# Expert stage of the ViT tower: separate scatter-index buffers, changed waits on reloading the place ring, and a new TensorE step order with expert loads as steps of their own

A Trainium2 kernel in raw Bass, reviewed for correctness before it was run.

## The reference

~~~python
import numpy as np
import jax
import jax.numpy as jnp
def _softmax(x, axis=-1):
    return jax.nn.softmax(x, axis=axis)
def _gelu(x):
    return jax.nn.gelu(x, approximate=True)
def _silu(x):
    return jax.nn.silu(x)
def _sigmoid(x):
    return jax.nn.sigmoid(x)
def _layernorm(x, axis=-1, eps=1e-05):
    m = jnp.mean(x, axis=axis, keepdims=True)
    v = jnp.var(x, axis=axis, keepdims=True)
    return (x - m) / jnp.sqrt(v + eps)
def _scatter_add(tgt, idx, src, axis=0):
    return tgt.at[idx].add(src)
def _segment_sum(src, seg, n):
    return jax.ops.segment_sum(src, seg, n)
kernel_name = 'mk_vit_tower_cls_d1_tok_img512_r4_1a79b3'
def setup_inputs(seed: int=0):
    np.random.seed(seed)
    _w = jnp.asarray
    def _rec_inputs():
        import jax
        import jax.numpy as jnp
        _rk = jax.random.key(seed)
        x = -0.000178447 + 0.99995 * jax.random.normal(jax.random.fold_in(_rk, 1), (128, 3, 176, 208), jnp.float32)
        cls_tok = 0.02 * jax.random.normal(jax.random.fold_in(_rk, 5), (1, 1, 128), jnp.float32)
        return (x, cls_tok)
    x, cls_tok = _rec_inputs()
    def _L0_tok_setup():
        import jax, jax.numpy as jnp
        import numpy as np
        P1, P2, C = (16, 16, 3)
        PW, PH = (176 // P1, 208 // P2)
        key = jax.random.key(seed)
        k1, k2, k3, k4, k5 = jax.random.split(key, 5)
        B, D = (64, 128)
        patch_dim = P1 * P2 * C
        return {'x': jax.random.normal(k1, (B, C, PW * P1, PH * P2), dtype=jnp.float32), 'W': jax.random.normal(k2, (D, patch_dim), dtype=jnp.float32) * 0.02, 'b': jax.random.normal(k3, (D,), dtype=jnp.float32) * 0.02, 'cls_token': jax.random.uniform(k4, (1, 1, D), dtype=jnp.float32), 'pos_emb': jax.random.normal(k5, (1, PW * PH + 1, 1), dtype=jnp.float32)}
    _L0_tok_all = _L0_tok_setup()
    _L0_tok_in = {k: v for k, v in _L0_tok_all.items() if k in ('W', 'b', 'cls_token', 'pos_emb')}
    del _L0_tok_all
    def _L0_attn_setup():
        import jax, jax.numpy as jnp
        import numpy as np
        N_LAYERS = 2
        D = 128
        N = 16
        O = 128
        B = 4
        L = 512
        LN_EPS = 1e-05
        def _combine(e1, e2):
            a1, u1 = e1
            a2, u2 = e2
            return (a1 * a2, a2 * u1 + u2)
        key = jax.random.key(seed)
        ks = jax.random.split(key, 10)
        s = D ** (-0.5)
        inp = {'x': jax.random.normal(ks[0], (B, L, D), jnp.float32), 'A_log': jax.random.normal(ks[1], (N_LAYERS, D, N), jnp.float32) * 0.5, 'W_B': jax.random.normal(ks[2], (N_LAYERS, D, N), jnp.float32) * s, 'b_B': jnp.zeros((N_LAYERS, N), jnp.float32), 'W_C': jax.random.normal(ks[3], (N_LAYERS, D, N), jnp.float32) * s, 'b_C': jnp.zeros((N_LAYERS, N), jnp.float32), 'W_dt': jax.random.normal(ks[4], (N_LAYERS, D, D), jnp.float32) * s, 'b_dt': jnp.zeros((N_LAYERS, D), jnp.float32), 'D_skip': jnp.ones((N_LAYERS, D), jnp.float32), 'W_mix': jax.random.normal(ks[5], (N_LAYERS, D, D), jnp.float32) * s, 'b_mix': jnp.zeros((N_LAYERS, D), jnp.float32), 'ln_g': jnp.ones((N_LAYERS, D), jnp.float32), 'ln_b': jnp.zeros((N_LAYERS, D), jnp.float32), 'W_dec': jax.random.normal(ks[6], (D, O), jnp.float32) * s, 'b_dec': jnp.zeros((O,), jnp.float32)}
        return inp
    _L0_attn_all = _L0_attn_setup()
    _L0_attn_in = {k: v for k, v in _L0_attn_all.items() if k in ('A_log', 'W_B', 'b_B', 'W_C', 'b_C', 'W_dt', 'b_dt', 'D_skip', 'W_mix', 'b_mix', 'ln_g', 'ln_b', 'W_dec', 'b_dec')}
    del _L0_attn_all
    def _L0_ffn_setup():
        import jax, jax.numpy as jnp
        import numpy as np
        B, S, D, H, E = (4, 512, 128, 8, 8)
        FF = 4 * D
        HD = D // H
        EPS = 1e-05
        def _layernorm(x, g, b):
            mu = jnp.mean(x, axis=-1, keepdims=True)
            var = jnp.mean((x - mu) ** 2, axis=-1, keepdims=True)
            return (x - mu) * jax.lax.rsqrt(var + EPS) * g + b
        key = jax.random.key(seed)
        ks = jax.random.split(key, 16)
        s = 0.02
        return {'x': jax.random.normal(ks[0], (B, S, D), dtype=jnp.float32), 'ln1_g': jnp.ones((D,), jnp.float32), 'ln1_b': jnp.zeros((D,), jnp.float32), 'Wq': jax.random.normal(ks[1], (D, D), jnp.float32) * s, 'bq': jnp.zeros((D,), jnp.float32), 'Wk': jax.random.normal(ks[2], (D, D), jnp.float32) * s, 'bk': jnp.zeros((D,), jnp.float32), 'Wv': jax.random.normal(ks[3], (D, D), jnp.float32) * s, 'bv': jnp.zeros((D,), jnp.float32), 'Wo': jax.random.normal(ks[4], (D, D), jnp.float32) * s, 'bo': jnp.zeros((D,), jnp.float32), 'gate_W': jax.random.normal(ks[5], (D, E), jnp.float32) * s, 'gate_b': jnp.zeros((E,), jnp.float32), 'W1': jax.random.normal(ks[6], (E, D, FF), jnp.float32) * s, 'b1': jnp.zeros((E, FF), jnp.float32), 'W2': jax.random.normal(ks[7], (E, FF, D), jnp.float32) * s, 'b2': jnp.zeros((E, D), jnp.float32)}
    _L0_ffn_all = _L0_ffn_setup()
    _L0_ffn_in = {k: v for k, v in _L0_ffn_all.items() if k in ('ln1_g', 'ln1_b', 'Wq', 'bq', 'Wk', 'bk', 'Wv', 'bv', 'Wo', 'bo', 'gate_W', 'gate_b', 'W1', 'b1', 'W2', 'b2')}
    del _L0_ffn_all
    return {'x': x, 'cls_tok': cls_tok, 'L0_tok_W': _L0_tok_in['W'], 'L0_tok_b': _L0_tok_in['b'], 'L0_tok_cls_token': _L0_tok_in['cls_token'], 'L0_tok_pos_emb': _L0_tok_in['pos_emb'], 'L0_attn_A_log': _L0_attn_in['A_log'], 'L0_attn_W_B': _L0_attn_in['W_B'], 'L0_attn_b_B': _L0_attn_in['b_B'], 'L0_attn_W_C': _L0_attn_in['W_C'], 'L0_attn_b_C': _L0_attn_in['b_C'], 'L0_attn_W_dt': _L0_attn_in['W_dt'], 'L0_attn_b_dt': _L0_attn_in['b_dt'], 'L0_attn_D_skip': _L0_attn_in['D_skip'], 'L0_attn_W_mix': _L0_attn_in['W_mix'], 'L0_attn_b_mix': _L0_attn_in['b_mix'], 'L0_attn_ln_g': _L0_attn_in['ln_g'], 'L0_attn_ln_b': _L0_attn_in['ln_b'], 'L0_attn_W_dec': _L0_attn_in['W_dec'], 'L0_attn_b_dec': _L0_attn_in['b_dec'], 'L0_ffn_ln1_g': _L0_ffn_in['ln1_g'], 'L0_ffn_ln1_b': _L0_ffn_in['ln1_b'], 'L0_ffn_Wq': _L0_ffn_in['Wq'], 'L0_ffn_bq': _L0_ffn_in['bq'], 'L0_ffn_Wk': _L0_ffn_in['Wk'], 'L0_ffn_bk': _L0_ffn_in['bk'], 'L0_ffn_Wv': _L0_ffn_in['Wv'], 'L0_ffn_bv': _L0_ffn_in['bv'], 'L0_ffn_Wo': _L0_ffn_in['Wo'], 'L0_ffn_bo': _L0_ffn_in['bo'], 'L0_ffn_gate_W': _L0_ffn_in['gate_W'], 'L0_ffn_gate_b': _L0_ffn_in['gate_b'], 'L0_ffn_W1': _L0_ffn_in['W1'], 'L0_ffn_b1': _L0_ffn_in['b1'], 'L0_ffn_W2': _L0_ffn_in['W2'], 'L0_ffn_b2': _L0_ffn_in['b2']}
def reference(x, cls_tok, L0_tok_W, L0_tok_b, L0_tok_cls_token, L0_tok_pos_emb, L0_attn_A_log, L0_attn_W_B, L0_attn_b_B, L0_attn_W_C, L0_attn_b_C, L0_attn_W_dt, L0_attn_b_dt, L0_attn_D_skip, L0_attn_W_mix, L0_attn_b_mix, L0_attn_ln_g, L0_attn_ln_b, L0_attn_W_dec, L0_attn_b_dec, L0_ffn_ln1_g, L0_ffn_ln1_b, L0_ffn_Wq, L0_ffn_bq, L0_ffn_Wk, L0_ffn_bk, L0_ffn_Wv, L0_ffn_bv, L0_ffn_Wo, L0_ffn_bo, L0_ffn_gate_W, L0_ffn_gate_b, L0_ffn_W1, L0_ffn_b1, L0_ffn_W2, L0_ffn_b2):
    import jax
    import jax.numpy as jnp
    def _L0_tok_ref(x, W, b, cls_token, pos_emb):
        import jax, jax.numpy as jnp
        import numpy as np
        P1, P2, C = (16, 16, 3)
        PW, PH = (176 // P1, 208 // P2)
        B = x.shape[0]
        patches = x.reshape(B, C, PW, P1, PH, P2)
        patches = patches.transpose(0, 2, 4, 3, 5, 1).reshape(B, PW * PH, P1 * P2 * C)
        proj = jnp.einsum('bnp,dp->bnd', patches, W) + b
        cls = jnp.broadcast_to(cls_token, (B, 1, cls_token.shape[-1]))
        out = jnp.concatenate([cls, proj], axis=1) + pos_emb
        return out
    def _L0_attn_ref(x, A_log, W_B, b_B, W_C, b_C, W_dt, b_dt, D_skip, W_mix, b_mix, ln_g, ln_b, W_dec, b_dec):
        import jax, jax.numpy as jnp
        import numpy as np
        N_LAYERS = 2
        D = 128
        N = 16
        O = 128
        B = 4
        L = 512
        LN_EPS = 1e-05
        def _combine(e1, e2):
            a1, u1 = e1
            a2, u2 = e2
            return (a1 * a2, a2 * u1 + u2)
        h_in = x
        for i in range(N_LAYERS):
            A = -jnp.exp(A_log[i])
            Bm = h_in @ W_B[i] + b_B[i]
            Cm = h_in @ W_C[i] + b_C[i]
            dt = jax.nn.softplus(h_in @ W_dt[i] + b_dt[i])
            a = jnp.exp(dt[..., None] * A)
            u = (dt * h_in)[..., None] * Bm[:, :, None, :]
            _, h = jax.lax.associative_scan(_combine, (a, u), axis=1)
            y = jnp.einsum('bln,bldn->bld', Cm, h) + D_skip[i] * h_in
            y = jax.nn.gelu(y, approximate=False)
            y = y @ W_mix[i] + b_mix[i]
            mu = jnp.mean(y, axis=-1, keepdims=True)
            var = jnp.var(y, axis=-1, keepdims=True)
            y = (y - mu) / jnp.sqrt(var + LN_EPS) * ln_g[i] + ln_b[i]
            h_in = h_in + y
        return h_in @ W_dec + b_dec
    def _L0_ffn_ref(x, ln1_g, ln1_b, Wq, bq, Wk, bk, Wv, bv, Wo, bo, gate_W, gate_b, W1, b1, W2, b2):
        import jax, jax.numpy as jnp
        import numpy as np
        B, S, D, H, E = (4, 512, 128, 8, 8)
        FF = 4 * D
        HD = D // H
        EPS = 1e-05
        def _layernorm(x, g, b):
            mu = jnp.mean(x, axis=-1, keepdims=True)
            var = jnp.mean((x - mu) ** 2, axis=-1, keepdims=True)
            return (x - mu) * jax.lax.rsqrt(var + EPS) * g + b
        b, s, d = x.shape
        q = (x @ Wq + bq).reshape(b, s, H, HD)
        k = (x @ Wk + bk).reshape(b, s, H, HD)
        v = (x @ Wv + bv).reshape(b, s, H, HD)
        scores = jnp.einsum('bqhd,bkhd->bhqk', q, k) / jnp.sqrt(jnp.float32(HD))
        attn = jax.nn.softmax(scores, axis=-1)
        o = jnp.einsum('bhqk,bkhd->bqhd', attn, v).reshape(b, s, d) @ Wo + bo
        h = _layernorm(x + o, ln1_g, ln1_b)
        t = h.reshape(b * s, d)
        probs = jax.nn.softmax(t @ gate_W + gate_b, axis=-1)
        idx = jnp.argmax(probs, axis=-1)
        gw = jnp.max(probs, axis=-1)
        hid = jax.nn.gelu(jnp.einsum('nd,edf->enf', t, W1) + b1[:, None, :])
        out_all = jnp.einsum('enf,efd->end', hid, W2) + b2[:, None, :]
        onehot = jax.nn.one_hot(idx, E, dtype=t.dtype)
        out = jnp.einsum('ne,end->nd', onehot, out_all)
        out = out * gw[:, None]
        return out.reshape(b, s, d)
    h = _L0_tok_ref(x, L0_tok_W, L0_tok_b, L0_tok_cls_token, L0_tok_pos_emb)
    h = jnp.concatenate([jnp.broadcast_to(cls_tok, (h.shape[0], 1, h.shape[2])), h], axis=1)
    h = h + _L0_attn_ref(_layernorm(h, axis=-1), L0_attn_A_log, L0_attn_W_B, L0_attn_b_B, L0_attn_W_C, L0_attn_b_C, L0_attn_W_dt, L0_attn_b_dt, L0_attn_D_skip, L0_attn_W_mix, L0_attn_b_mix, L0_attn_ln_g, L0_attn_ln_b, L0_attn_W_dec, L0_attn_b_dec)
    h = h + _L0_ffn_ref(_layernorm(h, axis=-1), L0_ffn_ln1_g, L0_ffn_ln1_b, L0_ffn_Wq, L0_ffn_bq, L0_ffn_Wk, L0_ffn_bk, L0_ffn_Wv, L0_ffn_bv, L0_ffn_Wo, L0_ffn_bo, L0_ffn_gate_W, L0_ffn_gate_b, L0_ffn_W1, L0_ffn_b1, L0_ffn_W2, L0_ffn_b2)
    return h
_drawn_inputs = setup_inputs
def setup_inputs(seed=0):
    import zlib
    import numpy as np
    out = dict(_drawn_inputs(seed))
    spreads = {'L0_attn_b_B': (0.0, 0.1),
     'L0_attn_b_C': (0.0, 0.1),
     'L0_attn_b_dt': (0.0, 0.1),
     'L0_attn_D_skip': (1.0, 0.2),
     'L0_attn_b_mix': (0.0, 0.1),
     'L0_attn_ln_g': (1.0, 0.2),
     'L0_attn_ln_b': (0.0, 0.1),
     'L0_attn_b_dec': (0.0, 0.1),
     'L0_ffn_ln1_g': (1.0, 0.6),
     'L0_ffn_ln1_b': (0.0, 0.8),
     'L0_ffn_bq': (0.0, 0.8),
     'L0_ffn_bk': (0.0, 0.8),
     'L0_ffn_bv': (0.0, 0.8),
     'L0_ffn_bo': (0.0, 0.8),
     'L0_ffn_gate_b': (0.0, 0.8),
     'L0_ffn_b1': (0.0, 0.8),
     'L0_ffn_b2': (0.0, 0.8)}
    factors = {'L0_ffn_Wq': 8.0,
     'L0_ffn_Wk': 8.0,
     'L0_ffn_Wv': 8.0,
     'L0_ffn_Wo': 8.0,
     'L0_ffn_gate_W': 6.183,
     'L0_ffn_W1': 8.0,
     'L0_ffn_W2': 8.0}
    for name, (base, spread) in spreads.items():
        noise = np.random.default_rng([zlib.crc32(name.encode()), seed]).standard_normal(out[name].shape)
        drawn = base * np.exp(spread * noise) if base else spread * noise
        out[name] = jnp.asarray(drawn.astype(out[name].dtype))
    for name, factor in factors.items():
        out[name] = (out[name] * factor).astype(out[name].dtype)
    return out
~~~

## The kernel before

This version passed the check below.

Parts that the change does not touch are left out, as marked.

~~~python
from contextlib import ExitStack
import concourse.bass as bass
from concourse import mybir
ALU = mybir.AluOpType
ACT = mybir.ActivationFunctionType
F32 = mybir.dt.float32
BF16 = mybir.dt.bfloat16
I32 = mybir.dt.int32
U32 = mybir.dt.uint32
AX = mybir.AxisListType.X
P = 128
D = 128
B = 128
CH, PSZ = 3, 16
PW, PH = 11, 13
NPATCH = PW * PH
L = NPATCH + 2
NST = 16
EPS = 1e-5
def at_least(eng, sem, value):
    if isinstance(value, int) and value <= 0:
        return
# ... lines 23 to 34 left out
def embed_patches(nc, x, W, identity_ready, ident, proj_dram, stored):
    SLAB = PSZ * PH * PSZ
    KC = CH * 2
    PIX = CH * PSZ * PSZ
    NBLK = [4, 4, 4, 1]
    NB = len(NBLK)
    TURNS = NB * KC
    HALF = KC // 2
    with ExitStack() as ctx:
        sb = lambda n, s, d=F32: ctx.enter_context(nc.sbuf_tensor(n, s, d))
        ps = lambda n, s, d=F32: ctx.enter_context(nc.psum_tensor(n, s, d))
        made = []
        def sem(name):
            made.append(ctx.enter_context(nc.semaphore(name)))
# ... lines 49 to 64 left out
        out = proj_dram.rearrange("d w b h -> w d (b h)")
        def steps(eng, body):
            for t in (0, 1, 2):
                body(t, t % 2, t // 2)
# ... lines 69 to 122 left out
        def _(dve):
# ... lines 124 to 138 left out
            def step(t, par, before):
                for blk, nph in enumerate(NBLK):
                    n = t * NB + blk
                    at_least(dve, acc_done, n - 1)
                    for k in range(0, KC, 2):
                        dve.wait_ge(turned, n * KC + k + 1)
                        nc.vector.tensor_copy(pix[blk % 2][:, k, 0:nph * P],
                                              tp[:, (blk * KC + k) % 4, 0:nph * P]).then_inc(pix_even, 1)
                    if not isinstance(t, int) or t + 1 < PW:
                        order(t + 1, 1 - par, before + par, blk)
            for blk in range(NB):
                order(0, 0, 0, blk)
            steps(dve, step)
        @block.scalar
        def _(act):
            def take_product(n, blk, par, before):
                nph, col = NBLK[blk], 4 * blk
                act.wait_ge(acc_done, n + 1)
                if blk == 0:
                    at_least(act, stored[par], 16 * before)
                nc.scalar.activation(res[par][:, :, col:col + nph].rearrange("p r c -> p c r"),
                                     acc[:, blk % 2, 0:nph * P].rearrange("p (c r) -> p c r", r=B),
                                     ACT.Copy).then_inc(acc_copied, 1)
            def step(t, par, before):
                for blk, nph in enumerate(NBLK):
# ... lines 164 to 169 left out
                    if blk:
                        take_product(n - 1, blk - 1, par, before)
                    elif not isinstance(t, int) or t:
                        take_product(n - 1, NB - 1, 1 - par, None)
            steps(act, step)
            take_product(PW * NB - 1, NB - 1, (PW - 1) % 2, None)
        @block.gpsimd
        def _(pool):
            def step(t, par, before):
                pool.wait_ge(acc_copied, (t + 1) * NB)
                pool.dma_start(out[t], res[par][:, :, :].rearrange("p b h -> p (b h)")).then_inc(stored[par], 16)
            steps(pool, step)
            pool.wait_ge(stored[0], 16 * (PW // 2 + 1))
            pool.wait_ge(stored[1], 16 * (PW // 2))
G = 3
T = G * L
NGROUP = -(-B // G)
PAIRS = NST // 2
RING = 4
PARTS = 3
EXP_LN_SET = "natural_log_exp_and_others"
NBC = 2 * NST
def ssm_layers(nc, prm, ident, proj_dram, h1_dram, ngroup=NGROUP):
    with ExitStack() as ctx:
        sb = lambda n, s, d=F32: ctx.enter_context(nc.sbuf_tensor(n, s, d))
        ps = lambda n, s, d=F32: ctx.enter_context(nc.psum_tensor(n, s, d))
        made = []
        def sem(name):
            made.append(ctx.enter_context(nc.semaphore(name)))
# ... lines 199 to 239 left out
        zdec = sb("zdec", [D, T])
        res = sb("res_a", [D, G, L])
        outb = sb("outb", [D, G, L])
        a = [sb(f"a{i}", [D, 2, G, L]) for i in range(RING)]
# ... lines 244 to 252 left out
        with nc.Block() as block:
# ... lines 254 to 299 left out
            def _(dve):
# ... lines 301 to 315 left out
                for g in range(G):
                    ins = nc.vector.tensor_copy(h0[:, g, 0:2], pos[:, 0:2])
                    ins = nc.vector.memset(res[:, g, 0:2], 0.0)
                ins.then_inc(s_dve, 1)
                dve.wait_ge(s_dve, 10)
                for g in range(G):
                    ins = nc.vector.tensor_copy(res[:, g, 0:2], pos_out[:, 0:2])
                ins.then_inc(s_dve, 1)
                dve.wait_ge(s_pe, 2)
# ... lines 325 to 332 left out
        y_made, gelu_made, mix_mm, yc_made, var_mm, rstd_made, yn_made, hin_next = (sem(n) for n in (
            "y_made", "gelu_made", "mix_mm", "yc_made", "var_mm", "rstd_made", "yn_made", "hin_next"))
        (proj_in, h0_made, h0c_mm, h0c_made, var0_mm, rstd0_made, hin0_made, again_in, res_made, hin1_moved,
         dec_mm, out_made, out_stored) = (sem(n) for n in (
             "proj_in", "h0_made", "h0c_mm", "h0c_made", "var0_mm", "rstd0_made", "hin0_made", "again_in", "res_made",
             "hin1_moved", "dec_mm", "out_made", "out_stored"))
        mm_free = sem("mm_free")
# ... lines 340 to 513 left out
        def post1_pool(pool, g):
            pool.wait_ge(again_in, 16 * (g + 1))
            at_least(pool, out_made, g)
            for k in range(G):
                ins = nc.gpsimd.tensor_tensor(grid(res[:, k, 2:L]), proj_again[:, :, k, :], grid(pos_out[:, 2:L]), ALU.add)
            ins.then_inc(res_made, 1)
        def pre1_dve_move(dve, s, g, post):
            dve.wait_ge(hin_next, s - 1 if post is None else post + 1)
# ... lines 522 to 526 left out
        def post1_dve(dve, g, taken):
            dve.wait_ge(dec_mm, g + 1)
            dve.wait_ge(res_made, g + 1)
            at_least(dve, out_stored, 16 * g)
            nc.vector.tensor_tensor(flat(outb), mm, flat(res), ALU.add).then_inc(mm_free, 1)
            dve.wait_ge(mm_free, taken + 1)
            dve.sem_inc(out_made, 1)
        MM_POST, MM_PRE = (2, 3), (4, 2)
        BEFORE_LOOP = MM_PRE[0] + MM_POST[0] + MM_PRE[0] + MM_PRE[1] + MM_POST[0] + MM_PRE[0]
        PER_ROUND = sum(MM_POST) + sum(MM_PRE)
# ... lines 537 to 576 left out
        def _(sp):
            start = lambda g: min(G * g, B - G) if isinstance(g, int) else G * g
            def load(buf, done, last_read, g):
                at_least(sp, last_read, g)
                sp.dma_start(buf[:, :, :, :], proj_dram[:, :, bass.ds(start(g), G), :]).then_inc(done, 16)
            def store(g):
                sp.wait_ge(out_made, g + 1)
                sp.dma_start(h1_dram[:, bass.ds(start(g), G), :], outb[:, :, :]).then_inc(out_stored, 16)
            load(proj, proj_in, h0_made, 0)
            load(proj, proj_in, h0_made, 1)
            load(proj_again, again_in, res_made, 0)
            load(proj, proj_in, h0_made, 2)
            store(0)
            with sp.Fori(1, ngroup - 3) as g:
                load(proj_again, again_in, res_made, g)
                load(proj, proj_in, h0_made, g + 2)
                store(g)
            for g in range(ngroup - 3, ngroup):
                load(proj_again, again_in, res_made, g)
                if g + 2 < ngroup:
                    load(proj, proj_in, h0_made, g + 2)
# ... lines 598 to 688 left out
H, HD = 8, 16
E = 8
Q = 4
NQUAD = B // Q
TAIL = L - P
TP = 32
SLOTS = Q + 1
W5 = SLOTS * P
HS = H + 2
LAG = {"pt": 2, "pv": 3}
CAP = B * L
TILES = B * L // P + E - 1
TABLE = E * CAP + (TILES + 1) * P
NO_TOKEN = 1 << 20
ROW = 2 * D + 1
def attention_and_routing(nc, prm, ident, h1_dram, rows_dram, table_dram, tile_start, tile_expert, dma, nquad=NQUAD):
    with ExitStack() as ctx:
        sb = lambda n, s, d=F32: ctx.enter_context(nc.sbuf_tensor(n, s, d))
        ps = lambda n, s, d=F32: ctx.enter_context(nc.psum_tensor(n, s, d))
        made = []
        def sem(name):
            made.append(ctx.enter_context(nc.semaphore(name)))
# ... lines 711 to 721 left out
        rev = sb("rev", [P, E])
        p_int, p_low, p_high = sb("p_int", [P, 1], I32), sb("p_low", [P, 1], I32), sb("p_high", [P, 1], I32)
        p_f, low_f, high_f = sb("p_f", [P, 1]), sb("low_f", [P, 1]), sb("high_f", [P, 1])
        rev_int = sb("rev_int", [P, E], I32)
        valid = sb("valid", [P, SLOTS])
        skip = sb("skip", [P, SLOTS])
        token = sb("token", [P, SLOTS])
        region = sb("region", [P, E])
        base = sb("base", [1, E])
        count, upto, count_int = sb("count", [1, E]), sb("upto", [1, E]), sb("count_int", [1, E], I32)
        past = sb("past", [1, TILES, E])
        of_tile, tile_no, tile_int = sb("of_tile", [1, TILES]), sb("tile_no", [1, TILES]), sb("tile_int", [1, TILES], I32)
        blank = sb("blank", [P, TABLE // P], I32)
        hT = [sb(f"hT{i}", [D, W5]) for i in range(2)]
        h_tok = [sb(f"h_tok{i}", [P, SLOTS, D]) for i in range(2)]
# ... lines 737 to 750 left out
        rstd = [sb(f"rstd_b{i}", [P, SLOTS]) for i in range(2)]
        logit, lexp, eq, onehot, place = (sb(n, [P, SLOTS, E]) for n in ("logit", "lexp", "eq", "onehot", "place"))
        lmax, lsum, first, where = (sb(n, [P, SLOTS]) for n in ("lmax", "lsum", "first", "where"))
        where_int, token_int = sb("where_int", [P, SLOTS], I32), sb("token_int", [P, SLOTS], I32)
        k_heads = [sb(f"k_heads{i}", [D, H, L]) for i in range(2)]
        e = [sb(f"e{i}", [P, HS, L]) for i in range(4)]
# ... lines 757 to 766 left out
        with nc.Block() as block:
# ... lines 768 to 836 left out
            def _(pe):
                pe.wait_ge(s_dve, 13)
                pe.matmul(m_ps[:, 0, 0:D], b_vrep[:, :], w_o[:, :], start=True, stop=True).then_inc(s_pe, 1)
        sems = lambda names: [sem("b_" + n) for n in names.split()]
        k_ready, s_mm, s_max, s_sub, e_exp, s_sum, s_rec, p_made, pv_half, pv_mm, oT_made = sems(
            "k_ready s_mm s_max s_sub e_exp s_sum s_rec p_made pv_half pv_mm oT_made")
        pt_mm, pT_copied = sems("pt_mm pT_copied")
        h_mm, h_tok_made, st0, agg0, lnv0, rstd0, x_made, x_bo_made, x_mm, xT_made = sems(
            "h_mm h_tok_made st0 agg0 lnv0 rstd0 x_made x_bo_made x_mm xT_made")
        q_mm, qT_made, k_mm, kT_made, v_mm, v_made = sems("q_mm qT_made k_mm kT_made v_mm v_made")
        wo_mm, r_made, st1, agg1, lnv1, rstd1, n_made, g_made, t_made, t_mm, tT_made = sems(
            "wo_mm r_made st1 agg1 lnv1 rstd1 n_made g_made t_made t_mm tT_made")
        logit_mm, logit_made, lmax_made, lsub_made, lexp_made, lsum_made, gw_made = sems(
            "logit_mm logit_made lmax_made lsub_made lexp_made lsum_made gw_made")
        eq_made, eqv_made, first_made, one_made, onehot_made, rank_mm, place_made, placed_one, region_made = sems(
            "eq_made eqv_made first_made one_made onehot_made rank_mm place_made placed_one region_made")
        where_made, where_skip, where_ready, token_ready, token_next = sems(
            "where_made where_skip where_ready token_ready token_next")
        token_seen, tiles_step = sems("token_seen tiles_step")
        AHEAD = {"h": 2, "x": 2, "q": 1, "k": 1, "v": 1, "wo": -1, "t": -2, "logit": -2, "rank": -2}
        ORDER = []
# ... lines 858 to 865 left out
        TAKEN = {"pt": pT_copied, "pv": oT_made, "wo": r_made, "h": h_tok_made, "x": xT_made, "q": qT_made,
                 "k": kT_made, "v": v_made, "t": tT_made, "logit": logit_made, "rank": region_made}
        def runs(q, kind, i):
            if not isinstance(q, int):
                return True
            if kind in ("pt", "pv"):
# ... lines 872 to 893 left out
        def load_h(sp, r, par):
            at_least(sp, h_mm, 2 * (r - 1))
            sp.dma_start(hT[par][:, 0:Q * P].rearrange("d (i t) -> d i t", i=Q),
                         h1_dram[:, bass.ds(Q * r, Q), 0:P]).then_inc(h_in[par], 16)
            sp.dma_start(hT[par][:, Q * P:W5].rearrange("d (i t) -> d i t", i=Q)[:, :, 0:TAIL],
                         h1_dram[:, bass.ds(Q * r, Q), P:L]).then_inc(h_in[par], 16)
        def turn_h(pe, q, r, par):
            pe.wait_ge(h_in[par], 16 * (r - par) + 32)
            wait_bank(pe, q, "h", 0, 0)
            for s in range(Q):
                ins = pe.transpose(m_ps[:, bank("h", 0, 0), s * P:(s + 1) * P], hT[par][:, s * P:(s + 1) * P], ident[:, :])
            ins.then_inc(h_mm, 1)
            wait_bank(pe, q, "h", 0, 1)
            pe.transpose(m_ps[:, bank("h", 0, 1), 0:P], hT[par][:, Q * P:W5], ident[:, :]).then_inc(h_mm, 1)
        def copy_h(act, r, par):
            at_least(act, h_stored[par], 40 * (r - par))
            act.wait_ge(h_mm, 2 * r + 1)
            nc.scalar.activation(h_tok[par][:, 0:Q, :], m_ps[:, bank("h", 0, 0), :].rearrange("p (s d) -> p s d", s=Q),
                                 ACT.Copy).then_inc(h_tok_made, 1)
            act.wait_ge(h_mm, 2 * r + 2)
            nc.scalar.activation(h_tok[par][:, Q, :], m_ps[:, bank("h", 0, 1), 0:P], ACT.Copy).then_inc(h_tok_made, 1)
        def norm_stats(dve, src, par, n, made, st, agg):
# ... lines 916 to 1028 left out
        S_PARTS = ((0, 2, 3), (2, 4, 2))
        def softmax(dve, m, i):
# ... lines 1031 to 1033 left out
            for b0, b1, n in S_PARTS:
                w = (b1 - b0) * n
                ins = nc.vector.tensor_reduce(smax[:, i, c:c + w].rearrange("p (b h) -> p b h", b=b1 - b0),
                                              s_ps[:, b0:b1, 0:n * L].rearrange("p b (h k) -> p b h k", h=n), AX, ALU.max)
                c += w
            ins.then_inc(s_max, 1)
# ... lines 1040 to 1161 left out
        def gain_and_bias(pool, r, par):
# ... lines 1163 to 1168 left out
            nc.gpsimd.tensor_tensor(t_tok[par][:, :, 0:D], g_tok[:, :, :], bc(ln_b), ALU.add).then_inc(t_made, 1)
        def turn_t(pe, q, r, par):
            pe.wait_ge(t_made, r + 1)
            turn(pe, q, "t", t_tok[par], t_mm)
        def copy_t(act, r):
            at_least(act, logit_mm, r)
            copy_turned(act, "t", tT, r, t_mm, tT_made)
        def gate(pe, q, r):
            pe.wait_ge(tT_made, 2 * (r + 1))
            wait_bank(pe, q, "logit", 0)
            for s in range(SLOTS):
# ... lines 1180 to 1184 left out
        def choose(dve, r):
# ... lines 1186 to 1189 left out
            dve.wait_ge(logit_made, r + 1)
            nc.vector.tensor_reduce(lmax[:, :], logit[:, :, :], AX, ALU.max).then_inc(lmax_made, 1)
            dve.wait_ge(lmax_made, r + 1)
            at_least(dve, lsum_made, r)
# ... lines 1194 to 1198 left out
            dve.wait_ge(eqv_made, r + 1)
            nc.vector.tensor_reduce(first[:, :], eq[:, :, :], AX, ALU.max).then_inc(first_made, 1)
            dve.wait_ge(first_made, r + 1)
            at_least(dve, rank_mm, r)
# ... lines 1203 to 1222 left out
        def places(dve, r, par):
# ... lines 1224 to 1229 left out
            at_least(dve, where_made, r)
            nc.vector.tensor_tensor(place[:, :, :], out[:, 0:SLOTS * E].rearrange("p (s x) -> p s x", x=E),
                                    bc_row(region[:, :]), ALU.add).then_inc(place_made, 1)
            dve.wait_ge(place_made, r + 1)
            nc.vector.tensor_tensor(region[:, :], region[:, :], out[:, 64:64 + E], ALU.add).then_inc(region_made, 1)
            nc.vector.tensor_tensor(place[:, :, :], place[:, :, :], onehot[:, :, :], ALU.mult).then_inc(placed_one, 1)
            dve.wait_ge(placed_one, r + 1)
            at_least(dve, where_skip, r)
            nc.vector.tensor_reduce(where[:, :], place[:, :, :], AX, ALU.add).then_inc(where_made, 1)
            dve.wait_ge(where_made, r + 1)
            at_least(dve, placed, 16 * SLOTS * r)
# ... lines 1241 to 1245 left out
        def store_h(sp, r, par):
            rows = rows_dram.rearrange("(i t) c -> t i c", t=L)
            sp.wait_ge(h_tok_made, 2 * (r + 1))
            sp.dma_start(rows[0:P, bass.ds(Q * r, Q), D + 1:ROW], h_tok[par][:, 0:Q, :]).then_inc(h_stored[par], 16)
            for i in range(Q):
                sp.dma_start(rows[P:L, bass.ds(Q * r + i, 1), D + 1:ROW],
                             h_tok[par][TP * i:TP * i + TAIL, Q:SLOTS, :]).then_inc(h_stored[par], 16)
        def store_t(sp, r, par):
            rows = rows_dram.rearrange("(i t) c -> t i c", t=L)
            sp.wait_ge(t_made, r + 1)
            sp.wait_ge(gw_made, r + 1)
            sp.dma_start(rows[0:P, bass.ds(Q * r, Q), 0:D + 1], t_tok[par][:, 0:Q, :]).then_inc(t_stored[par], 16)
            for i in range(Q):
                sp.dma_start(rows[P:L, bass.ds(Q * r + i, 1), 0:D + 1],
                             t_tok[par][TP * i:TP * i + TAIL, Q:SLOTS, :]).then_inc(t_stored[par], 16)
        def put_tokens(pool, r):
# ... lines 1262 to 1264 left out
            for s in range(SLOTS):
                pool.indirect_dma_start(table_dram, bass.IndirectOffsetOnAxis(where_int[:, s:s + 1], 0),
                                        token_int[:, s:s + 1], None, bounds_check=last,
                                        oob_is_err=False).then_inc(placed, 16)
# ... lines 1269 to 1276 left out
        def within(v, lo, hi):
            return not isinstance(v, int) or lo <= v < hi
        def tiles_of_experts(dve):
            num = [0]
# ... lines 1281 to 1296 left out
            step(nc.vector.tensor_scalar(of_tile[:, :], of_tile[:, :], float(E - 1), None, ALU.min))
            step(nc.vector.tensor_copy(tile_expert[:, :], of_tile[:, :]))
            step(nc.vector.tensor_tensor(past[:, :, :], past[:, :, :], over_e(count[:, :]), ALU.mult))
            step(nc.vector.tensor_reduce(of_tile[:, :], past[:, :, :], AX, ALU.add))
# ... lines 1301 to 1323 left out
        def _(pe):
            def body(q, par):
                there = lambda d: within(q + d, 0, nquad)
                for slot in range(Q):
# ... lines 1328 to 1338 left out
                    if slot == 0 and there(-2):
                        turn_t(pe, q, q - 2, par)
                    if slot == 1 and there(-2):
                        gate(pe, q, q - 2)
# ... lines 1343 to 1396 left out
                        stats_x(dve, q + 2, par)
                    if slot == 3 and there(-1):
                        stats_r(dve, q - 1)
                    if inside(m - 1):
                        denominators(dve, m - 1, (slot - 1) % Q)
                    if slot == 1 and there(2):
                        apply_x(dve, q + 2, par)
                    if slot == 3 and there(-1):
                        apply_r(dve, q - 1)
            quads(dve, body)
            tiles_of_experts(dve)
        @block.gpsimd
        def _(pool):
            def body(q, par):
                there = lambda d: within(q + d, 0, nquad)
                for slot in range(Q):
                    m = Q * q + slot
                    if inside(m + 1):
                        heads_of_k(pool, m + 1, (slot + 1) % Q, *((1 - par, q + 1) if slot == 3 else (par, q)))
                    if slot == 0 and there(-2):
                        gain_and_bias(pool, q - 2, par)
                    if inside(m - 1):
                        weights(pool, m - 1, (slot - 1) % Q)
                    if slot == 0 and there(0):
                        add_bo(pool, q, par)
                    if slot == 1 and there(-3):
                        put_tokens(pool, q - 3)
            pool.wait_ge(table_in, 16)
            quads(pool, body)
            pool.wait_ge(placed, 16 * SLOTS * nquad)
FF = 4 * D
FC = FF // P
RINGT = 8
def dma_semaphores(nc, ctx):
    counts = dict(proj_stored=2, loaded=1, table_in=1, t_stored=2, placed=1, h_in=2, h_stored=2, weights_in=1,
                  place_in=RINGT, row_in=RINGT, out_put=2)
    return {name: [ctx.enter_context(nc.semaphore(f"{name}_{i}")) for i in range(n)] for name, n in counts.items()}
def chosen_experts(nc, prm, ident, rows_dram, table_dram, tile_start, tile_expert, out, dma, tiles=TILES):
    with ExitStack() as ctx:
        sb = lambda n, s, d=F32: ctx.enter_context(nc.sbuf_tensor(n, s, d))
        ps = lambda n, s, d=F32: ctx.enter_context(nc.psum_tensor(n, s, d))
        sems = lambda names: [ctx.enter_context(nc.semaphore("c_" + n)) for n in names.split()]
        w1, b1 = sb("w1", [D, E * FF]), sb("b1", [P, E * FF])
        w2, b2 = sb("w2", [P, E * FC * D]), sb("b2", [P, E * D])
        place = [sb(f"place_c{i}", [P, 1], I32) for i in range(RINGT)]
        rows = [sb(f"rows_c{i}", [P, ROW]) for i in range(RINGT)]
        tT = [sb(f"tT_c{i}", [D, P]) for i in range(2)]
        pre = [sb(f"pre{i}", [P, FF]) for i in range(2)]
        hid = [sb(f"hid{i}", [P, FF]) for i in range(2)]
        hidT = [sb(f"hidT{i}", [P, FF]) for i in range(2)]
        ffn = [sb(f"ffn{i}", [P, D]) for i in range(2)]
        res = [sb(f"res_c{i}", [P, D]) for i in range(2)]
        t_ps = [ps(f"t_ps{i}", [P, 512]) for i in range(2)]
        h_ps = [ps(f"h_ps{i}", [P, FF]) for i in range(2)]
        hT_ps = [ps(f"hT_ps{i}", [P, FF]) for i in range(2)]
        o_ps = [ps(f"o_ps{i}", [P, 512]) for i in range(2)]
        weights_in = dma["weights_in"][0]
        cleared, t_turned, tT_made, h_mm, pre_made, hid_made, h_turned, hidT_made, o_mm, ffn_made, res_made, place_seen, res_seen = sems(
            "cleared t_turned tT_made h_mm pre_made hid_made h_turned hidT_made o_mm ffn_made res_made place_seen res_seen")
        place_in, row_in, out_put = dma["place_in"], dma["row_in"], dma["out_put"]
        def steps(eng, parts):
            def body(s, r):
                for part, delay in parts:
                    j = s - delay
                    if not isinstance(j, int) or 0 <= j < tiles:
                        part(eng, j, (r - delay) % RINGT)
            for s in range(RINGT):
                body(s, s)
            with eng.Fori(1, tiles // RINGT - 1) as k:
                for r in range(RINGT):
                    body(RINGT * k + r, r)
            for s in range(tiles - RINGT, tiles + parts[-1][1]):
                body(s, s % RINGT)
        turns = 16 // RINGT
        def load_place(sp, j, r):
            if not isinstance(j, int) or j >= RINGT:
                sp.wait_ge(out_put[r % 2], 8 * (j - RINGT - r % 2) + 16)
            start = sp.value_load(tile_start[0:1, bass.ds(j, 1)], min_val=0, max_val=TABLE - P)
            sp.dma_start(place[r][:, :], table_dram[bass.ds(start, P), :]).then_inc(place_in[r], 16)
        def gather(pool, j, r):
            last = pool.to_reg(B * L - 1)
            pool.wait_ge(place_in[r], turns * (j - r) + 16)
            pool.sem_inc(place_seen, 1)
            pool.indirect_dma_start(rows[r][:, :], None, rows_dram, bass.IndirectOffsetOnAxis(place[r][:, 0:1], 0),
                                    bounds_check=last, oob_is_err=False).then_inc(row_in[r], 16)
        def put(pool, j, r):
            last = pool.to_reg(B * L - 1)
            pool.wait_ge(res_made, j + 1)
            pool.sem_inc(res_seen, 1)
            pool.indirect_dma_start(out, bass.IndirectOffsetOnAxis(place[r][:, 0:1], 0), res[r % 2][:, :], None,
                                    bounds_check=last, oob_is_err=False).then_inc(out_put[r % 2], 16)
        def turn_t(pe, j, r):
            pe.wait_ge(row_in[r], turns * (j - r) + 16)
            at_least(pe, tT_made, j - 1)
            pe.transpose(t_ps[r % 2][:, 0:P], rows[r][:, 0:D], ident[:, :]).then_inc(t_turned, 1)
        def copy_t(act, j, r):
            act.wait_ge(t_turned, j + 1)
            at_least(act, h_mm, j - 1)
            nc.scalar.activation(tT[r % 2][:, :], t_ps[r % 2][:, 0:P], ACT.Copy).then_inc(tT_made, 1)
        def hidden(pe, j, r):
            e = pe.value_load(tile_expert[0:1, bass.ds(j, 1)], min_val=0, max_val=E - 1)
            pe.wait_ge(tT_made, j + 1)
            at_least(pe, pre_made, j - 1)
            pe.matmul(h_ps[r % 2][:, :], tT[r % 2][:, :], w1[:, bass.ds(e * FF, FF)], start=True, stop=True).then_inc(h_mm, 1)
        def add_b1(dve, j, r):
            e = dve.value_load(tile_expert[0:1, bass.ds(j, 1)], min_val=0, max_val=E - 1)
            dve.wait_ge(h_mm, j + 1)
            at_least(dve, hid_made, j - 1)
            nc.vector.tensor_tensor(pre[r % 2][:, :], h_ps[r % 2][:, :], b1[:, bass.ds(e * FF, FF)], ALU.add).then_inc(pre_made, 1)
        def gelu(act, j, r):
            act.wait_ge(pre_made, j + 1)
            at_least(act, h_turned, j - 1)
            nc.scalar.activation(hid[r % 2][:, :], pre[r % 2][:, :], ACT.Gelu_apprx_tanh).then_inc(hid_made, 1)
        def turn_hidden(pe, j, r):
            pe.wait_ge(hid_made, j + 1)
            at_least(pe, hidT_made, j - 1)
            for c in range(FC):
                ins = pe.transpose(hT_ps[r % 2][:, c * P:(c + 1) * P], hid[r % 2][:, c * P:(c + 1) * P], ident[:, :])
            ins.then_inc(h_turned, 1)
        def copy_hidden(act, j, r):
            act.wait_ge(h_turned, j + 1)
            at_least(act, o_mm, j - 1)
            nc.scalar.activation(hidT[r % 2][:, :], hT_ps[r % 2][:, :], ACT.Copy).then_inc(hidT_made, 1)
        def output(pe, j, r):
            e = pe.value_load(tile_expert[0:1, bass.ds(j, 1)], min_val=0, max_val=E - 1)
            pe.wait_ge(hidT_made, j + 1)
            at_least(pe, ffn_made, j - 1)
            for c in range(FC):
                ins = pe.matmul(o_ps[r % 2][:, 0:D], hidT[r % 2][:, c * P:(c + 1) * P],
                                w2[:, bass.ds(e * (FC * D) + c * D, D)], start=(c == 0), stop=(c == FC - 1))
            ins.then_inc(o_mm, 1)
        def add_b2(dve, j, r):
            e = dve.value_load(tile_expert[0:1, bass.ds(j, 1)], min_val=0, max_val=E - 1)
            dve.wait_ge(o_mm, j + 1)
            at_least(dve, res_made, j - 1)
            nc.vector.tensor_tensor(ffn[r % 2][:, :], o_ps[r % 2][:, 0:D], b2[:, bass.ds(e * D, D)], ALU.add).then_inc(ffn_made, 1)
            dve.wait_ge(ffn_made, j + 1)
            if not isinstance(j, int) or j >= 2:
                dve.wait_ge(out_put[r % 2], 8 * (j - r % 2))
            nc.vector.scalar_tensor_tensor(out=res[r % 2][:, :], in0=ffn[r % 2][:, :], scalar=rows[r][:, D:D + 1],
                                           in1=rows[r][:, D + 1:ROW], op0=ALU.mult, op1=ALU.add).then_inc(res_made, 1)
        block = ctx.enter_context(nc.Block())
        @block.sync
        def _(sp):
            sp.dma_start(w1[:, :].rearrange("d (e f) -> d e f", e=E), prm["W1"].rearrange("e d f -> d e f")).then_inc(weights_in, 16)
            steps(sp, [(load_place, 0)])
        @block.scalar
        def _(act):
            bc = lambda v, n: v.rearrange("e f -> (e f)").rearrange("(o n) -> o n", o=1).broadcast_to([P, n])
            act.dma_start(b1[:, :], bc(prm["b1"], E * FF)).then_inc(weights_in, 16)
            act.dma_start(b2[:, :], bc(prm["b2"], E * D)).then_inc(weights_in, 16)
            act.dma_start(w2[:, :].rearrange("p (e c d) -> p e c d", e=E, c=FC),
                          prm["W2"].rearrange("e (c p) d -> p e c d", p=P)).then_inc(weights_in, 16)
            steps(act, [(copy_t, 3), (gelu, 4), (copy_hidden, 5)])
        @block.gpsimd
        def _(pool):
            pool.wait_ge(cleared, 1)
            steps(pool, [(gather, 1), (put, 7)])
            for i in range(2):
                pool.wait_ge(out_put[i], 8 * tiles)
        @block.tensor
        def _(pe):
            pe.wait_ge(weights_in, 64)
            steps(pe, [(turn_t, 3), (hidden, 4), (turn_hidden, 5), (output, 6)])
        @block.vector
        def _(dve):
            for r in rows:
                ins = nc.vector.memset(r[:, :], 0.0)
            ins.then_inc(cleared, 1)
            dve.wait_ge(weights_in, 64)
            steps(dve, [(add_b1, 4), (add_b2, 6)])
def vit_tower(nc, x, cls_tok, tok_W, tok_b, tok_cls_token, tok_pos_emb, A_log, W_B, b_B, W_C, b_C, W_dt, b_dt, D_skip,
              W_mix, b_mix, ln_g, ln_b, W_dec, b_dec, ln1_g, ln1_b, Wq, bq, Wk, bk, Wv, bv, Wo, bo, gate_W, gate_b,
              W1, b1, W2, b2, out):
    proj_dram = nc.dram_tensor("proj", [D, PW, B, PH], F32).ap()
    h1_dram = nc.dram_tensor("h1", [D, B, L], F32).ap()
    rows_dram = nc.dram_tensor("rows", [B * L, ROW], F32).ap()
    table_dram = nc.dram_tensor("table", [TABLE, 1], I32).ap()
    with ExitStack() as ctx:
        ident = ctx.enter_context(nc.sbuf_tensor("ident", [P, P], F32))
        tile_start = ctx.enter_context(nc.sbuf_tensor("tile_start", [1, TILES], I32))
        tile_expert = ctx.enter_context(nc.sbuf_tensor("tile_expert", [1, TILES], I32))
        identity_ready = ctx.enter_context(nc.semaphore("identity_ready"))
        dma = dma_semaphores(nc, ctx)
        with nc.Block() as block:
            @block.gpsimd
            def _(pool):
                nc.gpsimd.memset(ident[:, :], 0.0).then_inc(identity_ready, 1)
                pool.wait_ge(identity_ready, 1)
                pool.affine_select(out=ident[:, :], in_=ident[:, :], compare_op=ALU.not_equal, fill=1.0, base=0,
                                   pattern=[[-1, P]], channel_multiplier=1).then_inc(identity_ready, 1)
        embed_patches(nc, x, tok_W, identity_ready, ident, proj_dram, dma["proj_stored"])
        ssm_layers(nc, dict(W_B=W_B, W_C=W_C, b_B=b_B, b_C=b_C, A_log=A_log, W_dt=W_dt, W_mix=W_mix, W_dec=W_dec,
                            pos=tok_pos_emb, b_tok=tok_b, b_dec=b_dec, cls0=cls_tok, cls1=tok_cls_token, b_dt=b_dt,
                            b_mix=b_mix, D_skip=D_skip, ln_g=ln_g, ln_b=ln_b), ident, proj_dram, h1_dram)
        attention_and_routing(nc, dict(ln1_g=ln1_g, ln1_b=ln1_b, Wq=Wq, bq=bq, Wk=Wk, bk=bk, Wv=Wv, bv=bv, Wo=Wo, bo=bo,
                                       gate_W=gate_W, gate_b=gate_b), ident, h1_dram, rows_dram, table_dram,
                              tile_start, tile_expert, dma)
        chosen_experts(nc, dict(W1=W1, b1=b1, W2=W2, b2=b2), ident, rows_dram, table_dram, tile_start, tile_expert,
                       out.rearrange("b t d -> (b t) d"), dma)
_INS = ['x', 'cls_tok', 'L0_tok_W', 'L0_tok_b', 'L0_tok_cls_token', 'L0_tok_pos_emb', 'L0_attn_A_log', 'L0_attn_W_B',
        'L0_attn_b_B', 'L0_attn_W_C', 'L0_attn_b_C', 'L0_attn_W_dt', 'L0_attn_b_dt', 'L0_attn_D_skip', 'L0_attn_W_mix',
        'L0_attn_b_mix', 'L0_attn_ln_g', 'L0_attn_ln_b', 'L0_attn_W_dec', 'L0_attn_b_dec', 'L0_ffn_ln1_g', 'L0_ffn_ln1_b',
        'L0_ffn_Wq', 'L0_ffn_bq', 'L0_ffn_Wk', 'L0_ffn_bk', 'L0_ffn_Wv', 'L0_ffn_bv', 'L0_ffn_Wo', 'L0_ffn_bo',
        'L0_ffn_gate_W', 'L0_ffn_gate_b', 'L0_ffn_W1', 'L0_ffn_b1', 'L0_ffn_W2', 'L0_ffn_b2']
_OUTS = [((128, 145, 128), 'float32')]
def kernel(**inputs):
    import numpy as _np
    import concourse.bacc as _bacc
    from concourse import mybir as _mybir
    from concourse.bass_utils import run_bass_kernel_spmd as _run
    nc = _bacc.Bacc("TRN2", target_bir_lowering=False, num_devices=1)
    arrays, args = {}, []
    for name in _INS:
        a = _np.ascontiguousarray(inputs[name])
        arrays[f"in_{name}_dram"] = a
        args.append(nc.dram_tensor(f"in_{name}_dram", a.shape, _mybir.dt.from_np(a.dtype), kind="ExternalInput").ap())
    for i, (shape, dtype) in enumerate(_OUTS):
        dt = _mybir.dt.from_np(_np.dtype(dtype))
        args.append(nc.dram_tensor(f"out_{i}_dram", shape, dt, kind="ExternalOutput").ap())
# ... lines 1617 to 1621 left out
~~~

## The change

The ring slot `place[r]` was held until the scatter of its tile had landed, because the scatter took its row indices from it. The indices are now copied to `target[r]` on VectorE, so the next load of the slot needs only that the tile's result and its index copy exist. On TensorE the expert number is loaded ahead of use, and `turn_t` is moved between `turn_hidden` and `output`, so that register loads and waits hide behind other work. The drain length of `steps` becomes the largest delay, since the last part no longer needs to be the longest.

~~~diff
--- before.py
+++ after.py
@@ -1438,8 +1438,9 @@
         sems = lambda names: [ctx.enter_context(nc.semaphore("c_" + n)) for n in names.split()]
         w1, b1 = sb("w1", [D, E * FF]), sb("b1", [P, E * FF])
         w2, b2 = sb("w2", [P, E * FC * D]), sb("b2", [P, E * D])
         place = [sb(f"place_c{i}", [P, 1], I32) for i in range(RINGT)]
+        target = [sb(f"target{i}", [P, 1], I32) for i in range(RINGT)]
         rows = [sb(f"rows_c{i}", [P, ROW]) for i in range(RINGT)]
         tT = [sb(f"tT_c{i}", [D, P]) for i in range(2)]
         pre = [sb(f"pre{i}", [P, FF]) for i in range(2)]
         hid = [sb(f"hid{i}", [P, FF]) for i in range(2)]
@@ -1450,10 +1451,10 @@
         h_ps = [ps(f"h_ps{i}", [P, FF]) for i in range(2)]
         hT_ps = [ps(f"hT_ps{i}", [P, FF]) for i in range(2)]
         o_ps = [ps(f"o_ps{i}", [P, 512]) for i in range(2)]
         weights_in = dma["weights_in"][0]
-        cleared, t_turned, tT_made, h_mm, pre_made, hid_made, h_turned, hidT_made, o_mm, ffn_made, res_made, place_seen, res_seen = sems(
-            "cleared t_turned tT_made h_mm pre_made hid_made h_turned hidT_made o_mm ffn_made res_made place_seen res_seen")
+        cleared, t_turned, tT_made, h_mm, pre_made, hid_made, h_turned, hidT_made, o_mm, ffn_made, res_made, target_made, place_seen, res_seen = sems(
+            "cleared t_turned tT_made h_mm pre_made hid_made h_turned hidT_made o_mm ffn_made res_made target_made place_seen res_seen")
         place_in, row_in, out_put = dma["place_in"], dma["row_in"], dma["out_put"]
         def steps(eng, parts):
             def body(s, r):
                 for part, delay in parts:
@@ -1464,27 +1465,32 @@
                 body(s, s)
             with eng.Fori(1, tiles // RINGT - 1) as k:
                 for r in range(RINGT):
                     body(RINGT * k + r, r)
-            for s in range(tiles - RINGT, tiles + parts[-1][1]):
+            for s in range(tiles - RINGT, tiles + max(delay for _, delay in parts)):
                 body(s, s % RINGT)
         turns = 16 // RINGT
         def load_place(sp, j, r):
-            if not isinstance(j, int) or j >= RINGT:
-                sp.wait_ge(out_put[r % 2], 8 * (j - RINGT - r % 2) + 16)
+            at_least(sp, res_made, j - RINGT + 1)
+            at_least(sp, target_made, j - RINGT + 1)
             start = sp.value_load(tile_start[0:1, bass.ds(j, 1)], min_val=0, max_val=TABLE - P)
             sp.dma_start(place[r][:, :], table_dram[bass.ds(start, P), :]).then_inc(place_in[r], 16)
         def gather(pool, j, r):
             last = pool.to_reg(B * L - 1)
             pool.wait_ge(place_in[r], turns * (j - r) + 16)
             pool.sem_inc(place_seen, 1)
             pool.indirect_dma_start(rows[r][:, :], None, rows_dram, bass.IndirectOffsetOnAxis(place[r][:, 0:1], 0),
                                     bounds_check=last, oob_is_err=False).then_inc(row_in[r], 16)
+        def keep_target(dve, j, r):
+            dve.wait_ge(place_in[r], turns * (j - r) + 16)
+            if not isinstance(j, int) or j >= RINGT:
+                dve.wait_ge(out_put[r % 2], 8 * (j - RINGT - r % 2) + 16)
+            nc.vector.tensor_copy(target[r][:, :], place[r][:, :]).then_inc(target_made, 1)
         def put(pool, j, r):
             last = pool.to_reg(B * L - 1)
             pool.wait_ge(res_made, j + 1)
             pool.sem_inc(res_seen, 1)
-            pool.indirect_dma_start(out, bass.IndirectOffsetOnAxis(place[r][:, 0:1], 0), res[r % 2][:, :], None,
+            pool.indirect_dma_start(out, bass.IndirectOffsetOnAxis(target[r][:, 0:1], 0), res[r % 2][:, :], None,
                                     bounds_check=last, oob_is_err=False).then_inc(out_put[r % 2], 16)
         def turn_t(pe, j, r):
             pe.wait_ge(row_in[r], turns * (j - r) + 16)
             at_least(pe, tT_made, j - 1)
@@ -1492,10 +1498,13 @@
         def copy_t(act, j, r):
             act.wait_ge(t_turned, j + 1)
             at_least(act, h_mm, j - 1)
             nc.scalar.activation(tT[r % 2][:, :], t_ps[r % 2][:, 0:P], ACT.Copy).then_inc(tT_made, 1)
+        expert = {}
+        def load_expert(pe, j, r):
+            expert[r] = pe.value_load(tile_expert[0:1, bass.ds(j, 1)], min_val=0, max_val=E - 1)
         def hidden(pe, j, r):
-            e = pe.value_load(tile_expert[0:1, bass.ds(j, 1)], min_val=0, max_val=E - 1)
+            e = expert[r]
             pe.wait_ge(tT_made, j + 1)
             at_least(pe, pre_made, j - 1)
             pe.matmul(h_ps[r % 2][:, :], tT[r % 2][:, :], w1[:, bass.ds(e * FF, FF)], start=True, stop=True).then_inc(h_mm, 1)
         def add_b1(dve, j, r):
@@ -1517,9 +1526,9 @@
             act.wait_ge(h_turned, j + 1)
             at_least(act, o_mm, j - 1)
             nc.scalar.activation(hidT[r % 2][:, :], hT_ps[r % 2][:, :], ACT.Copy).then_inc(hidT_made, 1)
         def output(pe, j, r):
-            e = pe.value_load(tile_expert[0:1, bass.ds(j, 1)], min_val=0, max_val=E - 1)
+            e = expert[r]
             pe.wait_ge(hidT_made, j + 1)
             at_least(pe, ffn_made, j - 1)
             for c in range(FC):
                 ins = pe.matmul(o_ps[r % 2][:, 0:D], hidT[r % 2][:, c * P:(c + 1) * P],
@@ -1556,16 +1565,16 @@
                 pool.wait_ge(out_put[i], 8 * tiles)
         @block.tensor
         def _(pe):
             pe.wait_ge(weights_in, 64)
-            steps(pe, [(turn_t, 3), (hidden, 4), (turn_hidden, 5), (output, 6)])
+            steps(pe, [(load_expert, 4), (hidden, 4), (load_expert, 6), (turn_hidden, 5), (turn_t, 3), (output, 6)])
         @block.vector
         def _(dve):
             for r in rows:
                 ins = nc.vector.memset(r[:, :], 0.0)
             ins.then_inc(cleared, 1)
             dve.wait_ge(weights_in, 64)
-            steps(dve, [(add_b1, 4), (add_b2, 6)])
+            steps(dve, [(keep_target, 2), (add_b1, 4), (add_b2, 6)])
 def vit_tower(nc, x, cls_tok, tok_W, tok_b, tok_cls_token, tok_pos_emb, A_log, W_B, b_B, W_C, b_C, W_dt, b_dt, D_skip,
               W_mix, b_mix, ln_g, ln_b, W_dec, b_dec, ln1_g, ln1_b, Wq, bq, Wk, bk, Wv, bv, Wo, bo, gate_W, gate_b,
               W1, b1, W2, b2, out):
     proj_dram = nc.dram_tensor("proj", [D, PW, B, PH], F32).ap()
~~~

## The check

The check is the build for the chip, then a run in the instruction-level simulator with its race detector on. The run must end, and the outputs must be finite and agree with the reference within bounds. The ways it can end:

A. it passes
B. a data race: two accesses to the same memory (SBUF, PSUM or DRAM) that nothing orders, a PSUM bank conflict among them
C. a semaphore race: a wait that different increments can meet, or an increment or clear that is not ordered with a wait and can change what the wait sees
D. deadlock or hang: instructions wait on each other for ever, whether the build finds the cycle, the simulator stops, or the run times out
E. NaN or inf turns up in an output or on the way
F. wrong values: finite, but they differ from the reference by more than the check allows
G. a read of memory that was never written or still holds another tile's data, or an access out of bounds
H. the build refuses the kernel: no space, an operand or instruction that the hardware rules do not allow, or a check of the builder such as low-precision accumulation
I. the chip stops the program with an error

## The review, before the run

`TILES` is 145 + 7 = 152, which is 19 rounds of 8. `steps` covers s = 0..7, then 8..143 in the loop, then 144 up to 152 + the largest delay. Every part still sees each j in 0..151 once.

**place[r].** `load_place` writes it; `gather` and `keep_target` read it. Load j waits for `at_least(sp, res_made, j - RINGT + 1)` and the same count of `target_made`.
- `target_made` covers the VectorE read of tile j-8.
- `res_made` covers the gather's read through row_in, turn_t, copy_t, hidden, add_b1, gelu, turn_hidden, copy_hidden, output and add_b2.
- Both waits on `place_in[r]` (Pool and VectorE) therefore precede the next 16 increments. The threshold `turns * (j - r) + 16` is 16 per round, which is right.

**rows[r].** The old wait on `out_put` also protected this buffer. Gather j+8 now follows load j+8, which follows `res_made >= j+1`. That increment sits on the `scalar_tensor_tensor` that last reads `rows[r]`, and `turn_t` j is earlier in the same chain. Safe.

**target[r].** VectorE writes it at step j+2, and `put` j reads it after `res_made >= j+1`. That increment comes from a later VectorE instruction, so in-order completion covers the copy. The kernel already relies on this, with one `cleared` increment for eight memsets.

Reuse waits for `out_put[r % 2]` at `8 * (j - RINGT - r % 2) + 16`. For j = 8 this is 16 (put 0); for j = 11 it is 8·2 + 16 = 32 (puts 1 and 3). Only one put per parity is in flight, because add_b2 j waits for `8 * (j - r % 2)`, which is put j-2. So no later put can fill the count early. For j ≥ 8 the same threshold was already met on VectorE by add_b2 j-6.

**First loop round.** With a delay of 2, j is symbolic from 6, so the guard `not isinstance(j, int)` emits the wait for j = 6 and 7. The values are 8·(6-8-0)+16 = 0 and 8·(7-8-1)+16 = 0. The wait is trivial and never negative, though an intermediate term is -2. This place deserves the least trust.

**Deadlock.** At step s, TensorE runs hidden(s-4), turn_hidden(s-5), turn_t(s-3), output(s-6).
- Each needs only work of earlier steps: copy_t(s-4), gelu(s-5), gather(s-3) issued at s-2, copy_hidden(s-6), and VectorE results of s-2.
- - VectorE needs TensorE of step s, load_place(s-2) from SP step s-2 and gelu(s-6) from ScalarE step s-2, plus put(s-8) from Pool step s-1 and put(s-10).
- ScalarE needs TensorE and VectorE of step s.
- SP needs res(s-8) from VectorE step s-2. No cycle.

**Reordered TensorE buffers.** `t_ps`, `h_ps`, `hT_ps` and `o_ps` are eight separate banks. Each reuse keeps its own semaphore (`tT_made`, `pre_made`, `hidT_made`, `ffn_made`), so none leaned on the old order.

**expert dict.** `load_expert` with delay 4 runs just before `hidden` with delay 4. The load with delay 6 runs before `output` with delay 6. The key r and the range test are the same, so no entry is stale, and the two keys differ by two slots. One value is live at a time; it now spans two transpose parts and their register-valued waits, a small register risk.

**Dtype.** The Vector engine page of the Trainium skill says integers go through fp32 and are exact below 2^24. Token numbers stay under 18560 and `NO_TOKEN` is 2^20, so `tensor_copy` is exact.

**Space and output.** Eight 4-byte columns and one semaphore are negligible. `res[r % 2]` and the final waits on `out_put` at 1216 = 16·76 are unchanged. Puts to `out` keep their earlier ordering.

Chances: A 89%, B 3%, C 3%, D 2%, E 0%, F 1%, G 0%, H 2%, I 0%.
Forecast: A.

## The result

The version passed the check.

## Which parts matter

Each of these was run through the same check:

- the change without its part at lines 1486 to 1486 (from `pool.indirect_dma_start(out, bass.IndirectOffsetOnAxis(place[r][:, 0:1`) of the kernel before: failed with a data race ("RaceCondition: Single-core race (core 0) / WRITE(place_c0) without proper synchronization with prior op READ(place_c0) that updates out_put_0 to 16, but this WRITE only waited on out_put_0 >= 0. The current op is SDMA packets on HWDGE queue of SP (qSPDynamicHW) engines 0,1,2,3,4,5,6,7,8,9,10,11,12,13,14,15 (#598 on engine 0). / Prior Instruction I-13709 :  PL DMACopy out=[dt.float32@out_0_dram_set:[[128, 18560], [1, 128]]] in=[dt.float32@res_c0_set:[[128, 128], [1, 128]], dt.int32@place_c0_set:[[1, 128], [1, 1]], R[Pool_val_18559_13705]] queue=qPoolDynam")

## Why

The change removes the wait on `out_put` before a place slot is reloaded, and moves the reader that needed it to another buffer. The run with one part left out shows that these two belong together.

**place[r].** `put` now takes its indices from `target[r][:, 0:1]`, so only `gather` and `keep_target` read `place[r]`.
- `load_place` j waits with `at_least(sp, res_made, j - RINGT + 1)` and `at_least(sp, target_made, j - RINGT + 1)`.
- For j = 8, the first reload of slot 0, both thresholds are 1.
- `target_made` 1 means that the copy of tile 0 is done. `res_made` 1 stands at the end of the chain row_in, turn_t, copy_t, hidden and onward to add_b2, so gather 0 has finished reading.

With `put` left on `place[r]`, the check failed: the write of `place_c0` was not ordered with the read "that updates out_put_0 to 16". That read is put 0, the first increment of `out_put[0]`. The cause can be counted. Put 0 waits for `res_made` at 0 + 1 = 1, and load 8 waits for the same value. One event released both, and nothing put the read first. The old wait, 8·(8 − 8 − 0) + 16 = 16 on `out_put[0]`, had supplied that order.

**target[r].** `keep_target` j runs at VectorE step j + 2 and add_b2 j at step j + 6. `put` waits only for `res_made`, so VectorE's own order carries the copy into that count. The next write of slot r must follow put j − 8. The guarded wait 8·(j − 8 − r % 2) + 16 equals 8·(j − 6 − r % 2), which add_b2 j − 6 already required on VectorE at step j. From j = 8 on the guarded wait is therefore redundant in this order. For j = 6 and 7, the first two symbolic values, it is 0.

**Counts on out_put.** Before `res_made` of tile j, add_b2 waits for 8·(j − r % 2), that is, for every earlier put of that parity. For j = 8 this is 64, four puts. Two puts of one parity are never in flight together, so the partial increments of a later put cannot satisfy an earlier wait.

**Expert numbers.** `load_expert` with delay 4 precedes `hidden`, and with delay 6 precedes `output`, each with the same key. By the code, dropping the second load would be a real slip. In the loop body at r = 0, `output` reads key 2, which was last filled at trace time by step 6 before the loop, for tile 2. On the second trip the tile is 10, so the value would no longer belong to it. Not run.

**Step order.** At step s, the matmul and transpose parts on TensorE take their input from ScalarE work of step s − 1 or from a gather issued at step s − 2, and their buffer-reuse waits name ScalarE or VectorE work of step s − 2. Their PSUM buffers keep their own semaphores. For every list in this version the last part also has the largest delay (0, 5, 7, 6, 6), so `max(delay for _, delay in parts)` changes no drain.

Only the left-out index was tested alone. Whether the `target_made` wait is needed is not settled, since add_b2 already follows the copy on VectorE. Nor is any gain in time.

## On a chip

The simulator's pass leaves open whether the indices written by `tensor_copy` to `target[r]` are always in SBUF when the count of a later VectorE instruction releases `put` on a chip. The PSUM page of the Trainium skill says that the VectorE queue is strict FIFO and that updates attached to an instruction fire on its completion, and the code puts further VectorE instructions between the two. No chip run is shown.

## The review in hindsight

The forecast of A was right. The deciding step was listing the readers of `place[r]` afresh, "`gather` and `keep_target` read it", and showing that `target_made` and the chain to `res_made` cover both. The left-out run shows that with `put` as a third reader the new waits are not enough.

One point was left out. The review gave least trust to the guarded `out_put` wait in `keep_target`, because of the intermediate term of -2 at j = 6 and 7; that was a fair doubt, and the check raised nothing there. Another tight place was the shared release: put j and load j + 8 both wait for `res_made` at j + 1, so the index operand of `put` alone keeps them apart. The review did not say this. It also did not note that the `max` in `steps` changes nothing here.

## What to carry to other kernels

When a wait before a buffer's reuse is replaced by an earlier event, list every reader of the buffer again, including the index operand of an indirect DMA, and check each against the new event. If a remaining reader and the next writer are released by the same semaphore value, that value does not order them; the run with the old index shows that as a race. When several DMAs share one semaphore, also check that no later one can be in flight together with those that the wait counts, since the DMA page of the Trainium skill says its early increments can fill the count.
